# A change to a kernel

A Trainium2 kernel in raw Bass. Each change is traced through the code before it is run; then its result is given, and at the end why.

## The inputs

From the reference program:

~~~python
kernel_name = 'mk_seq_postln_d1_jaxref_r8_e687d2'
_drawn_inputs = setup_inputs
def setup_inputs(seed: int=0):
    np.random.seed(seed)
    _w = jnp.asarray
    def _L0_attn_setup():
        import jax, jax.numpy as jnp
        import numpy as np
        DIM = 128
        HEADS = 16
        HEAD_DIM = DIM // HEADS
        FEAT = 32
        B, N = (4, 512)
        def _elu1(x):
            return jnp.where(x > 0, x + 1.0, jnp.exp(x))
        key = jax.random.key(seed)
        k_x, k_qkv, k_proj, k_wo, k_bo = jax.random.split(key, 5)
        x = jax.random.normal(k_x, (B, N, DIM), dtype=jnp.float32)
        w_qkv = jax.random.normal(k_qkv, (DIM, 3 * DIM), dtype=jnp.float32) * (1.0 / np.sqrt(DIM))
        proj_matrix = jax.random.normal(k_proj, (HEADS, HEAD_DIM, FEAT), dtype=jnp.float32) * (1.0 / np.sqrt(HEAD_DIM))
        w_out = jax.random.normal(k_wo, (DIM, DIM), dtype=jnp.float32) * (1.0 / np.sqrt(DIM))
        b_out = jax.random.normal(k_bo, (DIM,), dtype=jnp.float32) * 0.01
        return {'x': x, 'w_qkv': w_qkv, 'proj_matrix': proj_matrix, 'w_out': w_out, 'b_out': b_out}
    _L0_attn_in = _L0_attn_setup()
    def _L0_ffn_setup():
        import jax, jax.numpy as jnp
        import numpy as np
        B, S, H, F, E = (4, 256, 128, 512, 8)
        key = jax.random.key(seed)
        ks = jax.random.split(key, 8)
        s = 1.0 / np.sqrt(H)
        sf = 1.0 / np.sqrt(F)
        return {'x': jax.random.normal(ks[0], (B, S, H), jnp.float32), 'wr': jax.random.uniform(ks[1], (H, E), jnp.float32, -s, s), 'br': jax.random.uniform(ks[2], (E,), jnp.float32, -s, s), 'w1': jax.random.uniform(ks[3], (E, H, F), jnp.float32, -s, s), 'b1': jax.random.uniform(ks[4], (E, F), jnp.float32, -s, s), 'w2': jax.random.uniform(ks[5], (E, F, H), jnp.float32, -sf, sf), 'b2': jax.random.uniform(ks[6], (E, H), jnp.float32, -sf, sf)}
    _L0_ffn_in = _L0_ffn_setup()
    _d = {'L0_attn_x': _L0_attn_in['x'], 'L0_attn_w_qkv': _L0_attn_in['w_qkv'], 'L0_attn_proj_matrix': _L0_attn_in['proj_matrix'], 'L0_attn_w_out': _L0_attn_in['w_out'], 'L0_attn_b_out': _L0_attn_in['b_out'], 'L0_ffn_wr': _L0_ffn_in['wr'], 'L0_ffn_br': _L0_ffn_in['br'], 'L0_ffn_w1': _L0_ffn_in['w1'], 'L0_ffn_b1': _L0_ffn_in['b1'], 'L0_ffn_w2': _L0_ffn_in['w2'], 'L0_ffn_b2': _L0_ffn_in['b2']}
    _x0 = _d['L0_attn_x']
    _d['L0_attn_x'] = jax.random.normal(jax.random.fold_in(jax.random.key(seed), 1), (4, 1024, 128), dtype=_x0.dtype)
    del _x0
    return _d
def setup_inputs(seed=0):
    import zlib
    import numpy as np
    out = dict(_drawn_inputs(seed))
    spreads = {}
    factors = {'L0_ffn_b1': 3.144}
    for name, (base, spread) in spreads.items():
        noise = np.random.default_rng([zlib.crc32(name.encode()), seed]).standard_normal(out[name].shape)
        drawn = base * np.exp(spread * noise) if base else spread * noise
        out[name] = jnp.asarray(drawn.astype(out[name].dtype))
    for name, factor in factors.items():
        out[name] = (out[name] * factor).astype(out[name].dtype)
    return out
~~~

## The kernel

This version passes the check below. Parts that the changes do not touch are left out, as marked.

~~~python
from contextlib import ExitStack
import concourse.bass as bass
from concourse import mybir
F32 = mybir.dt.float32
F32R = mybir.dt.float32r
BF16 = mybir.dt.bfloat16
I32 = mybir.dt.int32
U32 = mybir.dt.uint32
ALU = mybir.AluOpType
ACT = mybir.ActivationFunctionType
AX = mybir.AxisListType
ENG = mybir.EngineType
P = 128
LN_EPS = 1e-5
DEN_EPS = 1e-8
def build(nc, x, w_qkv, proj, w_out, b_out, wr, br, w1, b1, w2, b2, out):
    B, N, D = x.shape
    H, HD, F = proj.shape
    E, _, FF = w1.shape
    T = B * N // P
    TB = N // P
    GT = 4
    G = T // GT
    NF = H * F
    C = NF // P
    HC = H // C
    CD = HC * HD
    FC = FF // P
    NT = T + E - 1
    CAP = B * N + P
# ... lines 31 to 34 left out
    out_rows = out.rearrange("b n d -> (b n) d")
    x_groups = x_rows.rearrange("(g i p) d -> g p i d", i=GT, p=P)
    sorted_rows = nc.dram_tensor("sorted_rows", [E * CAP, RW], F32, kind="Internal").ap()
    ctx = ExitStack()
    with ctx:
        def sb(name, shape, dt=F32):
            return ctx.enter_context(nc.sbuf_tensor(name, shape, dt))
        def sem(name):
            return ctx.enter_context(nc.semaphore(name))
        pair = [ctx.enter_context(nc.psum_tensor(f"pair{i}", [P, 1024], F32)) for i in range(3)]
        bank = [pair[i // 2][:, (i % 2) * 512:(i % 2 + 1) * 512] for i in range(6)]
        bank += [ctx.enter_context(nc.psum_tensor(f"bank{i}", [P, 512], F32)) for i in range(6, 8)]
        ident = sb("ident", [P, P])
        before = sb("before", [P, P], BF16)
# ... lines 49 to 55 left out
        wkv_part = sb("wkv_part", [P, 2, NF + D], F32R)
        block_mask = sb("block_mask", [P, 2 * D])
        ones_kv = sb("ones_kv", [P, CD])
        den_eps = sb("den_eps", [P, 1])
        zero = sb("zero", [P, 1])
        wout_sb = sb("wout_sb", [P, D])
# ... lines 62 to 71 stand in the diff
        VB = 4
        xr = sb("xr", [P, 2, GT, D])
        xT_all = sb("xT_all", [P, 2, T * P], F32R)
        kfeat = sb("kfeat", [P, 2, NF])
        vals = sb("vals", [P, VB, D])
        kvT = sb("kvT", [P, 2 * D])
        kv_diag = sb("kv_diag", [P, B * 2 * D])
        QB = 3
        XR = 4
        xg = sb("xg", [P, 2, GT, D])
        qexp = sb("qexp", [P, QB, 512])
        qfeat = sb("qfeat", [P, 2, C, 512])
# ... lines 84 to 113 left out
        tile_no = sb("tile_no", [1, NT])
        past = sb("past", [1, NT, E - 1])
        past_jump = sb("past_jump", [1, NT, E - 1])
        t_expert = sb("t_expert", [1, NT])
        t_jump = sb("t_jump", [1, NT])
        t_row = sb("t_row", [1, NT])
# ... lines 120 to 143 stand in the diff
        w_turned = sem("w_turned")
        w_turn_kept = sem("w_turn_kept")
        proj_ready = sem("proj_ready")
        w_feat_pre = sem("w_feat_pre")
        w_high = sem("w_high")
        w_low = sem("w_low")
        x_loaded = [sem("x_loaded0"), sem("x_loaded1")]
        x_turned = sem("x_turned")
# ... lines 152 to 170 left out
        attn_pre = sem("attn_pre")
# ... lines 172 to 193 left out
        row_ready = sem("row_ready")
        pick_ready = sem("pick_ready")
        next_ready = sem("next_ready")
        dest_ready = sem("dest_ready")
        scattered = [sem(f"scattered{i}") for i in range(XR)]
        tab_step = sem("tab_step")
# ... lines 200 to 214 stand in the diff
        ve3_ready = sem("ve3_ready")
# ... lines 216 to 222 stand in the diff
        def offset(eng, kind, table, t, most):
            if t == 0:
                eng.wait_ge(tab_step, TAB_A)
            if t == NA:
                eng.wait_ge(tab_step, TAB_A + TAB_B)
            return nc.values_load(table[0:1, t:t + 1], engines=(kind,), min_val=0, max_val=most,
                                  skip_runtime_bounds_check_because="made on the chip from counts that add up")
        def product(out, weights, moving, spans, stop=True):
            for w, m in ((0, 0), (0, 1), (1, 0)):
                for to, of in spans:
                    last = nc.tensor.matmul(out[:, to], weights[:, w, :], moving[:, m, of], start=(w + m == 0), stop=(w == 1))
            return last
        HALF = NF // 2
        kv_spans = [(slice(0, HALF), slice(0, HALF)), (slice(512, 512 + HALF + D), slice(HALF, NF + D))]
        keys = [pair[i][:, :].rearrange("p (a f) -> p a f", a=2)[:, :, 0:HALF] for i in range(3)]
        values = [pair[i][:, 512 + HALF:512 + HALF + D] for i in range(3)]
        kvT_part = [pair[i][:, HALF:512] for i in range(3)]
        kv_bank, xT_bank = bank[6], bank[7]
# ... lines 241 to 252 stand in the diff
        ORDER, t = [], -2
        for s in range(G + 4):
            ORDER.append(("group", s))
# ... lines 256 to 262 stand in the diff
        @block.sync
        def _(sp):
            sp.dma_start(wqkv_sb[:, :], w_qkv).then_inc(const_in, 16)
            sp.dma_start(proj_sb[:, :], proj.rearrange("h d f -> (h d) f")).then_inc(const_in, 16)
            sp.dma_start(xr[:, 0, :, :], x_groups[0]).then_inc(x_loaded[0], 16)
            sp.dma_start(xr[:, 1, :, :], x_groups[1]).then_inc(x_loaded[1], 16)
            sp.dma_start(wout_sb[:, :], w_out).then_inc(const_in, 16)
# ... lines 270 to 298 stand in the diff
                load_rows(t)
            sp.wait_ge(tab_step, TAB_A + 1)
            sp.wait_ge(pool_consts, 1)
            for e in range(E):
                at = sp.value_load(pad_at[0:1, e:e + 1], min_val=0, max_val=E * CAP - P)
                sp.dma_start(sorted_rows[bass.ds(at, P), :], pad_rows[:, :]).then_inc(padded, 16)
            sp.wait_ge(padded, 16 * E)
            for i in range(XR):
                sp.wait_ge(scattered[i], 16 * GT * G // XR)
# ... lines 308 to 310 left out
        def _(pool):
            g_ = nc.gpsimd
            g_.memset(ident[:, :], 1.0).then_inc(zeroed, 1)
            g_.memset(before[:, :], 1.0).then_inc(zeroed, 1)
            g_.memset(head_mask[:, :], 1.0).then_inc(zeroed, 1)
# ... lines 316 to 319 left out
            g_.memset(block_mask[:, :], 1.0).then_inc(zeroed, 1)
            g_.memset(onehot[:, :, :], 0.0)
            g_.memset(minus_half[:, :], -0.5)
            g_.memset(x1[:, :, :, :], 0.0).then_inc(zeroed, 1)
            g_.memset(pad_rows[:, :], 0.0).then_inc(zeroed, 1)
# ... lines 325 to 333 left out
            g_.affine_select(out=block_mask[:, :], in_=block_mask[:, :], compare_op=ALU.is_ge, fill=0.0, base=0,
                             pattern=[[0, 2 * C], [-F, HC], [0, HD]], channel_multiplier=1).then_inc(zeroed, 1)
            pool.wait_ge(zeroed, 8)
            g_.affine_select(out=head_mask[:, :], in_=head_mask[:, :], compare_op=ALU.is_ge, fill=0.0, base=HD - 1,
                             pattern=[[HD, H]], channel_multiplier=-1)
            g_.affine_select(out=block_mask[:, :], in_=block_mask[:, :], compare_op=ALU.is_ge, fill=0.0, base=F - 1,
                             pattern=[[0, 2 * C], [F, HC], [0, HD]], channel_multiplier=-1)
            g_.iota(expert_no[:, :], pattern=[[1, E]], base=0, channel_multiplier=0, allow_small_or_imprecise_dtypes=True)
            g_.iota(region[:, :], pattern=[[CAP, E]], base=0, channel_multiplier=0, allow_small_or_imprecise_dtypes=True)
# ... lines 343 to 355 stand in the diff
                    pool.wait_ge(const_in, 16 * 6)
                pool.wait_ge(xg_loaded[par], 16 * (g // 2 + 1))
                g_.tensor_tensor(xg[:, par, :, :], xg[:, par, :, :],
                                 bout_sb[:, :].unsqueeze(1).to_broadcast([P, GT, D]), ALU.add).then_inc(xb_done, 1)
            def inverse_deviation(g):
                par = g % 2
                pool.wait_ge(ve_ready, g + 1)
                reach(pool, x1_ready, g - 1)
                g_.tensor_tensor(rstd[:, par, :], var_eps[:, par, :], minus_half[:, :], ALU.pow).then_inc(rstd_ready, 1)
            def token_numbers(g):
                ring = g % XR
                if g >= XR:
                    pool.wait_ge(scattered[ring], 16 * GT * (g // XR))
                g_.iota(x1[:, ring, :, D:D + 1].bitcast(I32), pattern=[[P, GT], [0, 1]], base=g * GT * P,
                        channel_multiplier=1).then_inc(number_ready, 1)
            def scatter(g, tiles):
                ring = g % XR
# ... lines 373 to 375 left out
                for i in tiles:
                    g_.indirect_dma_start(out=sorted_rows, out_offset=bass.IndirectOffsetOnAxis(ap=dest[:, ring, i:i + 1], axis=0),
                                          in_=x1[:, ring, i, :], in_offset=None).then_inc(scattered[ring], 16)
            def group_step(s):
                if 0 <= s - 2 < G:
                    token_numbers(s - 2)
                    inverse_deviation(s - 2)
                if 0 <= s - 4 < G:
                    scatter(s - 4, range(GT))
# ... lines 385 to 402 stand in the diff
                else:
                    tile_step(s)
            for i in range(NY):
                pool.wait_ge(stored[i], 16 * len(range(i, NT, NY)))
        @block.tensor
        def _(pe):
            mm = nc.tensor.matmul
            pe.wait_ge(pool_consts, 1)
# ... lines 411 to 416 stand in the diff
                mm(bank[1 + i][:, :], wT[:, i, :], proj_diag[:, :, :].rearrange("p h f -> p (h f)"),
                   start=True, stop=True).then_inc(w_feat_pre, 1)
            pe.wait_ge(w_high, 3)
            pe.wait_ge(w_low, 3)
            def turn(t):
                b = t // TB
                pe.wait_ge(x_loaded[(t // GT) % 2], 16 * (b + 1))
                reach(pe, xT_low, t)
                nc.tensor.transpose(xT_bank[:, 0:P], xr[:, (t // GT) % 2, t % GT, :], ident[:, :]).then_inc(x_turned, 1)
            def keys_values(t):
# ... lines 427 to 430 left out
                product(pair[t % 3], xT_all[:, :, t * P:(t + 1) * P], wkv_part, kv_spans).then_inc(kv_pre, 1)
            def add_kv(t):
# ... lines 433 to 437 left out
                for a in range(2):
                    for k in range(C):
                        heads = slice(k * CD, (k + 1) * CD)
                        last = mm(kv_bank[heads, a * P:(a + 1) * P], ones_kv[:, :] if a else vals[:, t % VB, heads],
                                  kfeat[:, t % 2, k * P:(k + 1) * P],
                                  start=(t % TB == 0 and a == 0), stop=(t % TB == TB - 1), skip_group_check=True)
                last.then_inc(kv_added, 1)
            def turn_kv(b):
                pe.wait_ge(kvT_kept, b + 1)
                pe.wait_ge(k_done, min((b + 1) * TB + 2, T))
                for a in range(2):
                    last = nc.tensor.transpose(kvT_part[kvT_pair(b)][:, a * P:(a + 1) * P], kvT[:, a * P:(a + 1) * P], ident[:, :])
                last.then_inc(kvT_turned, 1)
# ... lines 451 to 459 left out
            def q_chunk(g, k):
                n = g * C + k
                reach(pe, q_done, n - QB + 1)
                product(q_bank[n % QB], wq_part[:, :, k * P:(k + 1) * P], xT_all[:, :, g * 512:(g + 1) * 512],
                        [(slice(0, 512), slice(0, 512))]).then_inc(q_pre, 1)
            def attend(g):
# ... lines 466 to 469 left out
                for a in range(2):
                    for k in range(C):
                        heads = slice(k * CD, (k + 1) * CD)
                        at = (b * 2 + a) * D + k * CD
                        last = mm((den_bank, num_bank)[a == 0][heads, :], kv_diag[:, at:at + CD], qfeat[:, g % 2, k, :],
                                  start=True, stop=True, skip_group_check=True)
                last.then_inc(attn_pre, 1)
            def project(g):
                pe.wait_ge(attnT_ready, g + 1)
                reach(pe, res_ready, g)
                for i in range(GT):
                    last = mm(o_bank[:, i * P:(i + 1) * P], attnT[:, g % 2, i * P:(i + 1) * P], wout_sb[:, :],
                              start=True, stop=True)
                last.then_inc(out_pre, 1)
            def turn_x1(g):
                pe.wait_ge(x1_ready, g + 1)
                reach(pe, x1T_ready, g)
                for i in range(GT):
                    last = nc.tensor.transpose(t2_bank[:, i * P:(i + 1) * P], x1[:, g % XR, i, 0:D], ident[:, :])
                last.then_inc(x1_turned, 1)
            def scores(g):
                pe.wait_ge(x1T_ready, g + 1)
                reach(pe, next_ready, g)
                for i in range(GT):
                    last = mm(s_bank[:, i * E:(i + 1) * E], x1T[:, g % 2, i * P:(i + 1) * P], wr_sb[:, :],
                              start=True, stop=True)
                last.then_inc(score_pre, 1)
            def ranks(g):
# ... lines 498 to 500 left out
                for i in range(GT):
                    last = mm(s_bank[:, 64 + (i + 1) * E:64 + (GT + 1) * E], ones_bf[:, :],
                              onehot[:, i:i + 1, :].to_broadcast([P, GT - i, E]), start=False, stop=(i == GT - 1))
                last.then_inc(rank_pre, 1)
            def group_step(s):
# ... lines 506 to 514 left out
                if 0 <= s - 2 < G:
                    project(s - 2)
                if 0 <= s - 1 < G:
                    attend(s - 1)
                if 0 <= s - 3 < G:
                    scores(s - 3)
                if s < G:
                    q_chunk(s, 3)
            w_at = {}
# ... lines 524 to 555 stand in the diff
                    turn(s + 2)
                if 0 <= s + 1 < NT:
                    up(s + 1)
# ... lines 559 to 567 stand in the diff
                else:
                    tile_step(s)
        @block.scalar
        def _(act):
            a_ = nc.scalar
            a_.preload_act_table_set("natural_log_exp_and_others")
            act.wait_ge(w_turned, 2)
            a_.copy(wT[:, :, :].rearrange("p a b -> p (a b)"), bank[0][:, 0:2 * P]).then_inc(w_turn_kept, 1)
            a_.copy(wkv_part[:, 0, NF:NF + D], wqkv_sb[:, 2 * D:3 * D]).then_inc(w_high, 1)
            for i in (1, 0):
                act.wait_ge(w_feat_pre, 2 - i)
                a_.copy((wq_part, wkv_part)[i][:, 0, 0:NF], bank[1 + i][:, :]).then_inc(w_high, 1)
            act.wait_ge(pool_consts, 1)
            def keep_xT(t):
                act.wait_ge(x_turned, t + 1)
                a_.copy(xT_all[:, 0, t * P:(t + 1) * P], xT_bank[:, 0:P]).then_inc(xT_high, 1)
            def exp_keys(t):
# ... lines 585 to 587 left out
                if t % 2:
                    a_.activation(e, keys[t % 3], ACT.Relu, bias=zero[:, :], scale=-1.0).then_inc(k_neg, 1)
                    act.wait_ge(k_neg, t // 2 + 1)
                    a_.activation(kexp[:, t % 3, :], kexp[:, t % 3, :], ACT.Exp, bias=zero[:, :], scale=-1.0).then_inc(k_exp, 1)
                else:
                    a_.activation(e, keys[t % 3], ACT.Exp).then_inc(k_exp, 1)
            def keep_values(t):
                reach(act, kv_added, t - VB + 1)
                a_.copy(vals[:, t % VB, :], values[t % 3]).then_inc(v_ready, 1)
            def keep_kvT(b):
                act.wait_ge(kv_added, (b + 1) * TB)
                reach(act, kvT_turned, b)
                a_.copy(kvT[:, :], kv_bank[:, 0:2 * P]).then_inc(kvT_kept, 1)
# ... lines 601 to 608 left out
            def exp_q(g, k):
# ... lines 610 to 612 left out
                if k in BY_RELU:
                    a_.activation(qexp[:, n % QB, :], q_bank[n % QB][:, :], ACT.Relu, bias=zero[:, :], scale=-1.0).then_inc(q_neg, 1)
                    act.wait_ge(q_neg, g * len(BY_RELU) + BY_RELU.index(k) + 1)
                    a_.activation(qexp[:, n % QB, :], qexp[:, n % QB, :], ACT.Exp, bias=zero[:, :], scale=-1.0).then_inc(q_exp, 1)
                else:
                    a_.activation(qexp[:, n % QB, :], q_bank[n % QB][:, :], ACT.Exp).then_inc(q_exp, 1)
            def inverse(g):
                act.wait_ge(attn_pre, g + 1)
                reach(act, rden_ready, g - 1)
                a_.activation(den_inv[:, g % 2, :], den_bank[:, :], ACT.Ln, bias=den_eps[:, :]).then_inc(log_ready, 1)
                act.wait_ge(log_ready, g + 1)
                a_.activation(den_inv[:, g % 2, :], den_inv[:, g % 2, :], ACT.Exp, bias=zero[:, :], scale=-1.0).then_inc(inv_ready, 1)
            def layer_norm(g):
                par = g % 2
                act.wait_ge(shift_ready, g + 1)
                act.wait_ge(number_ready, g + 1)
                for i in range(GT):
                    last = a_.activation(x1[:, g % XR, i, 0:D], res[:, par, i, :], ACT.Identity,
                                         bias=shift[:, par, i:i + 1], scale=rstd[:, par, i:i + 1])
                last.then_inc(x1_ready, 1)
            def keep_x1T(g):
                act.wait_ge(x1_turned, g + 1)
                reach(act, score_pre, g - 1)
                a_.copy(x1T[:, g % 2, :], t2_bank[:, :]).then_inc(x1T_ready, 1)
            def group_step(s):
# ... lines 638 to 640 left out
                if 0 <= s - 3 < G:
                    keep_x1T(s - 3)
                if s < G:
                    exp_q(s, 2)
                if 0 <= s - 1 < G:
                    inverse(s - 1)
                if s < G:
# ... lines 648 to 671 stand in the diff
                else:
                    tile_step(s)
        @block.vector
        def _(dve):
            v = nc.vector
            dve.wait_ge(pool_consts, 1)
# ... lines 678 to 683 stand in the diff
            for i in (1, 0):
                dve.wait_ge(w_high, 3 - i)
                part = (wq_part, wkv_part)[i]
                v.tensor_tensor(part[:, 1, 0:NF], bank[1 + i][:, :], part[:, 0, 0:NF].bitcast(F32), ALU.subtract).then_inc(w_low, 1)
            def low_part(t):
                dve.wait_ge(xT_high, t + 1)
                v.tensor_tensor(xT_all[:, 1, t * P:(t + 1) * P], xT_bank[:, 0:P], xT_all[:, 0, t * P:(t + 1) * P].bitcast(F32),
                                ALU.subtract).then_inc(xT_low, 1)
            def features(t):
# ... lines 693 to 702 left out
                if t % 2:
                    v.scalar_tensor_tensor(f, k, 0.0, e, ALU.max, ALU.add).then_inc(k_done, 1)
                else:
                    v.scalar_tensor_tensor(f, k, 1.0, e, ALU.add, ALU.max).then_inc(k_done, 1)
            def keep_kv(b):
                dve.wait_ge(kvT_turned, b + 1)
                v.tensor_tensor(kv_diag[:, b * 2 * D:(b + 1) * 2 * D], kvT_part[kvT_pair(b)], block_mask[:, :],
                                ALU.mult).then_inc(kv_kept, 1)
# ... lines 711 to 716 left out
            def q_features(g, k):
# ... lines 718 to 720 left out
                if k in BY_RELU:
                    v.scalar_tensor_tensor(qfeat[:, g % 2, k, :], q_bank[n % QB][:, :], 0.0, qexp[:, n % QB, :],
                                           ALU.max, ALU.add).then_inc(q_done, 1)
                else:
                    v.tensor_scalar(qexp[:, n % QB, :], qexp[:, n % QB, :], 1.0, None, ALU.min).then_inc(q_min, 1)
                    dve.wait_ge(q_min, g * (C - len(BY_RELU)) + k // 2 + 1)
                    v.scalar_tensor_tensor(qfeat[:, g % 2, k, :], q_bank[n % QB][:, :], 1.0, qexp[:, n % QB, :],
                                           ALU.add, ALU.max).then_inc(q_done, 1)
            def normalise_attn(g):
                dve.wait_ge(inv_ready, g + 1)
                v.scalar_tensor_tensor(newton[:, :], den_bank[:, :], DEN_EPS, den_inv[:, g % 2, :],
                                       ALU.add, ALU.mult).then_inc(newton_ready, 1)
                dve.wait_ge(newton_ready, g + 1)
                v.scalar_tensor_tensor(newton[:, :], newton[:, :], 2.0, den_inv[:, g % 2, :],
                                       ALU.subtract, ALU.mult).then_inc(rden_ready, 1)
                dve.wait_ge(rden_ready, g + 1)
                reach(dve, out_pre, g - 1)
                v.scalar_tensor_tensor(attnT[:, g % 2, :], num_bank[:, :], -1.0, newton[:, :],
                                       ALU.mult, ALU.mult).then_inc(attnT_ready, 1)
            def residual(g):
                par = g % 2
# ... lines 742 to 744 left out
                v.tensor_tensor(res[:, par, :, :], o_bank[:, :].rearrange("p (i d) -> p i d", i=GT), xg[:, par, :, :],
                                ALU.add).then_inc(res_ready, 1)
                dve.wait_ge(res_ready, g + 1)
                for i in range(GT):
                    last = v.bn_stats(stats[:, i, :], res[:, par, i, :])
                last.then_inc(stats_ready, 1)
                dve.wait_ge(stats_ready, g + 1)
                for i in range(GT):
                    last = v.bn_aggr(mean_var[:, par, i, :], stats[:, i, :])
                last.then_inc(mv_ready, 1)
                dve.wait_ge(mv_ready, g + 1)
                v.tensor_scalar(var_eps[:, par, :], mean_var[:, par, :, 1], LN_EPS, None, ALU.add).then_inc(ve_ready, 1)
            def shift_of(g):
                par = g % 2
                dve.wait_ge(rstd_ready, g + 1)
                reach(dve, x1_ready, g - 1)
                v.scalar_tensor_tensor(shift[:, par, :], mean_var[:, par, :, 0], -1.0, rstd[:, par, :],
                                       ALU.mult, ALU.mult).then_inc(shift_ready, 1)
            def route(g):
                dve.wait_ge(score_pre, g + 1)
                v.tensor_tensor(score[:, :, :], s_bank[:, 0:GT * E].rearrange("p (i e) -> p i e", e=E),
                                br_sb[:, :].unsqueeze(1).to_broadcast([P, GT, E]), ALU.add).then_inc(score_ready, 1)
                dve.wait_ge(score_ready, g + 1)
                for i in range(GT):
                    last = v.max(top[:, i, :], score[:, i, :])
                last.then_inc(top_ready, 1)
                dve.wait_ge(top_ready, g + 1)
                for i in range(GT):
                    last = v.max_index(top_at[:, i, :], top[:, i, :], score[:, i, :])
                last.then_inc(top_at_ready, 1)
                dve.wait_ge(top_at_ready, g + 1)
                v.tensor_tensor(onehot[:, 0:GT, :], expert_no[:, :].unsqueeze(1).to_broadcast([P, GT, E]),
                                top_at[:, :, 0:1].to_broadcast([P, GT, E]), ALU.is_equal).then_inc(onehot_ready, 1)
            def rows(g):
                ring = g % XR
# ... lines 780 to 783 left out
                v.tensor_tensor(row_of[:, :, :], slots[:, 0:GT, :], next_row[:, :].unsqueeze(1).to_broadcast([P, GT, E]),
                                ALU.add).then_inc(row_ready, 1)
                dve.wait_ge(row_ready, g + 1)
                v.tensor_tensor(next_row[:, :], slots[:, GT, :], next_row[:, :], ALU.add).then_inc(next_ready, 1)
                v.tensor_tensor(row_pick[:, :, :], row_of[:, :, :], onehot[:, 0:GT, :], ALU.mult).then_inc(pick_ready, 1)
                dve.wait_ge(pick_ready, g + 1)
                if g >= XR:
                    dve.wait_ge(scattered[ring], 16 * GT * (g // XR))
                with nc.allow_low_precision(reason="row numbers are exact integers"):
                    v.tensor_reduce(dest[:, ring, :], row_pick[:, :, :], AX.X, ALU.add).then_inc(dest_ready, 1)
# ... lines 794 to 811 left out
            def then(ins):
                done[0] += 1
                ins.then_inc(tab_step, 1)
                dve.wait_ge(tab_step, done[0])
# ... lines 816 to 820 left out
            def experts_of_tiles(lo, hi):
                tiles, n = slice(lo, hi), hi - lo
                then(v.tensor_tensor(past[:, tiles, :], tile_no[:, tiles].unsqueeze(2).to_broadcast([1, n, E - 1]),
                                     tiles_end[:, 1:E].unsqueeze(1).to_broadcast([1, n, E - 1]), ALU.is_ge))
                then(v.tensor_reduce(t_expert[:, tiles], past[:, tiles, :], AX.X, ALU.add))
                then(v.tensor_tensor(past_jump[:, tiles, :], past[:, tiles, :],
                                     jump[:, :].unsqueeze(1).to_broadcast([1, n, E - 1]), ALU.mult))
                then(v.tensor_reduce(t_jump[:, tiles], past_jump[:, tiles, :], AX.X, ALU.add))
                then(v.scalar_tensor_tensor(t_row[:, tiles], tile_no[:, tiles], float(P), t_jump[:, tiles], ALU.mult, ALU.add))
# ... lines 830 to 836 stand in the diff
                then(v.tensor_tensor_scan(tiles_end[:, 1:E + 1], ones_e[:, :], tiles_f[:, :], 0.0, ALU.mult, ALU.add))
                then(v.tensor_scalar(tiles_end[:, :], tiles_end[:, :], float(NA), None, ALU.min))
                then(v.tensor_tensor(first_tiles[:, :], tiles_end[:, 1:E + 1], tiles_end[:, 0:E], ALU.subtract))
                then(v.tensor_scalar(jump[:, :], first_tiles[:, 0:E - 1], -float(P), float(CAP), ALU.mult, ALU.add))
                experts_of_tiles(0, NA)
                then(v.tensor_copy(row_tab[:, 0:NA], t_row[:, 0:NA]))
                weights_of_tiles(0, NA)
                assert done[0] == TAB_A
            def last_tables_counts():
                dve.wait_ge(next_ready, G)
                then(v.tensor_copy(pad_at[:, :], next_row[0:1, :]))
                tiles_of_experts(P - 1)
                then(v.tensor_tensor(left[:, :], tiles_f[:, :], first_tiles[:, :], ALU.subtract))
                then(v.tensor_tensor_scan(tiles_end[:, 1:E + 1], ones_e[:, :], left[:, :], float(NA), ALU.mult, ALU.add))
                then(v.tensor_tensor(kept[:, :], tiles_f[:, 0:E - 1], first_tiles[:, 1:E], ALU.subtract))
            def last_tables_experts():
                then(v.tensor_scalar(jump[:, :], kept[:, :], -float(P), float(CAP), ALU.mult, ALU.add))
                then(v.tensor_scalar(base[:, :], first_tiles[:, 0:1], -float(NA), float(P), ALU.add, ALU.mult))
                experts_of_tiles(NA, NT)
            def last_tables_rows():
                then(v.tensor_scalar(row_tab[:, NA:NT], t_row[:, NA:NT], base[:, :], next_row[0:1, E - 1:E], ALU.add, ALU.min))
# ... lines 858 to 897 stand in the diff
                    if s == GA + 3:
                        first_tables()
                else:
                    tile_step(s)
                    if s in MORE_TABLES:
                        (last_tables_counts, last_tables_experts, last_tables_rows)[s - MORE_TABLES[0]]()
# ... lines 904 to 924 left out
~~~

## The check

Each version is built for the chip and then run in the instruction-level simulator with its race detector on. The run must end, and the outputs must be finite and agree with the reference within bounds. A version can fail by a data race, a semaphore race, a deadlock, NaN or inf, wrong values, a read of memory that it has not written, or a refusal by the build. The simulator fills memory that was never written with NaN and refuses most reads of bytes that still belong to an earlier tile.

## Change 1, to the kernel above

~~~diff
--- before.py
+++ after.py
@@ -62,10 +62,12 @@
         bout_sb = sb("bout_sb", [P, D])
         wr_sb = sb("wr_sb", [P, E])
         br_sb = sb("br_sb", [P, E])
-        w1_raw = sb("w1_raw", [P, 2, FF])
-        w1_part = sb("w1_part", [P, 2, E * FF], F32R)
+        WB = 6
+        w1_slot = sb("w1_slot", [P, WB, FF])
         w2_sb = sb("w2_sb", [P, E * FF])
-        b12_sb = sb("b12_sb", [P, E * (FF + D)])
+        b1_rows = sb("b1_rows", [E * FC, P])
+        b1_cols = sb("b1_cols", [P, E * FC])
+        b2_sb = sb("b2_sb", [P, E * D])
         minus_half = sb("minus_half", [P, GT])
         expert_no = sb("expert_no", [P, E])
         region = sb("region", [P, E])
@@ -120,24 +122,27 @@
         pad_at = sb("pad_at", [1, E], I32)
         row_tab = sb("row_tab", [1, NT], I32)
         w_tab = sb("w_tab", [1, NT], I32)
+        c_tab = sb("c_tab", [1, NT], I32)
         b_tab = sb("b_tab", [1, NT], I32)
         pad_rows = sb("pad_rows", [P, RW])
         XS = 12
         NY = 4
         xs = sb("xs", [P, XS, RW])
-        xsT = sb("xsT", [P, 2, 2, P], F32R)
-        res3 = sb("res3", [P, 2, D])
+        RB = 4
+        NP = (NT + 1) // 2
+        xsT = sb("xsT", [P, 2, P])
+        res3 = sb("res3", [P, RB, D])
         stats3 = sb("stats3", [P, 6])
-        mv3 = sb("mv3", [P, 2, 2])
-        ve3 = sb("ve3", [P, 2, 1])
-        rstd3 = sb("rstd3", [P, 2, 1])
-        shift3 = sb("shift3", [P, 2, 1])
+        mv3 = sb("mv3", [P, RB, 2])
+        ve3 = sb("ve3", [P, 2, 2])
+        rstd3 = sb("rstd3", [P, 2, 2])
         yx = sb("yx", [P, 2, D])
         y = sb("y", [P, NY, D])
         const_in = sem("const_in")
-        w1_loaded = [sem("w1_loaded0"), sem("w1_loaded1")]
-        w1_high = sem("w1_high")
-        w1_ready = sem("w1_ready")
+        w1_loaded = [sem(f"w1_loaded{i}") for i in range(WB)]
+        b1_in = sem("b1_in")
+        b1_turned = sem("b1_turned")
+        b1_ready = sem("b1_ready")
         ffn_in = sem("ffn_in")
         zeroed = sem("zeroed")
         pool_consts = sem("pool_consts")
@@ -200,15 +205,11 @@
         padded = sem("padded")
         xs_loaded = [sem(f"xs_loaded{i}") for i in range(XS)]
         xs_turned = sem("xs_turned")
-        xsT_high = sem("xsT_high")
-        xsT_low = sem("xsT_low")
+        xsT_ready = sem("xsT_ready")
         hid_pre = sem("hid_pre")
-        hid_ready = sem("hid_ready")
-        hid_turned = sem("hid_turned")
         hT_ready = sem("hT_ready")
         y_pre = sem("y_pre")
         yx_ready = sem("yx_ready")
-        shift3_ready = sem("shift3_ready")
         res3_ready = sem("res3_ready")
         stats3_ready = sem("stats3_ready")
         mv3_ready = sem("mv3_ready")
@@ -216,7 +217,7 @@
         rstd3_ready = sem("rstd3_ready")
         y_ready = sem("y_ready")
         stored = [sem(f"stored{i}") for i in range(NY)]
-        TAB_A, TAB_B = 16, 18
+        TAB_A, TAB_B = 17, 19
         def reach(eng, s, count):
             if not isinstance(count, int) or count > 0:
                 eng.wait_ge(s, count)
@@ -241,12 +242,12 @@
         def kvT_pair(b):
             return ((b + 1) * TB + 4) % 3 if b < B - 1 else 2
         kexp = qexp
-        hid, hT = qfeat[:, 0, 0:2, :], qfeat[:, 0, 2:4, :]
+        hT = qfeat[:, 0, 2:4, :]
         q_bank = [bank[0], bank[1], bank[2]]
         num_bank, den_bank = bank[3], bank[4]
         o_bank, t2_bank, s_bank = bank[5], bank[6], bank[7]
         BY_RELU = (0, 2)
-        xs_bank, h_bank, hT_bank, y_bank = bank[0], [bank[1], bank[2]], bank[3], bank[4]
+        xs_bank, h_bank, y_bank = bank[0], [bank[1], bank[2]], [bank[3], bank[4]]
         GA = 5
         NA = -((E * (P - 1) - GA * GT * P) // P)
         TILE_STEPS_AFTER = {G + 1: 4, G + 2: 4}
@@ -256,7 +257,7 @@
             for _ in range(TILE_STEPS_AFTER.get(s, 0)):
                 ORDER.append(("tile", t))
                 t += 1
-        ORDER += [("tile", i) for i in range(t, NT + 2)]
+        ORDER += [("tile", i) for i in range(t, NT + 3)]
         MORE_TABLES = range(t, t + 3)
         assert 0 < NA < NT and t + 4 < NA
         block = ctx.enter_context(nc.Block())
@@ -270,29 +271,28 @@
             sp.dma_start(bout_sb[:, :], b_out.rearrange("(a d) -> a d", a=1).to_broadcast([P, D])).then_inc(const_in, 16)
             sp.dma_start(wr_sb[:, :], wr).then_inc(const_in, 16)
             sp.dma_start(br_sb[:, :], br.rearrange("(a d) -> a d", a=1).to_broadcast([P, E])).then_inc(const_in, 16)
-            w1_rows = w1.rearrange("e h f -> (e h) f")
-            for i in range(2, max(G, E + 2)):
-                if i < G:
-                    sp.wait_ge(x_turned, (i - 1) * GT)
-                    sp.dma_start(xr[:, i % 2, :, :], x_groups[i]).then_inc(x_loaded[i % 2], 16)
-                if i - 2 < E:
-                    e = i - 2
-                    reach(sp, w1_ready, e - 1)
-                    sp.dma_start(w1_raw[:, e % 2, :], w1_rows[e * P:(e + 1) * P, :]).then_inc(w1_loaded[e % 2], 16)
+            sp.dma_start(b1_rows[:, :], b1.rearrange("e (c p) -> (e c) p", p=P)).then_inc(b1_in, 16)
+            for i in range(2, G):
+                sp.wait_ge(x_turned, (i - 1) * GT)
+                sp.dma_start(xr[:, i % 2, :, :], x_groups[i]).then_inc(x_loaded[i % 2], 16)
             sp.dma_start(w2_sb[:, :].rearrange("p (e c h) -> p e c h", e=E, c=FC),
                          w2.rearrange("e (c p) h -> p e c h", p=P)).then_inc(ffn_in, 16)
-            b12 = b12_sb[:, :].rearrange("p (e f) -> p e f", e=E)
-            sp.dma_start(b12[:, :, 0:FF], b1.unsqueeze(0).to_broadcast([P, E, FF])).then_inc(ffn_in, 16)
-            sp.dma_start(b12[:, :, FF:FF + D], b2.unsqueeze(0).to_broadcast([P, E, D])).then_inc(ffn_in, 16)
+            sp.dma_start(b2_sb[:, :].rearrange("p (e f) -> p e f", e=E),
+                         b2.unsqueeze(0).to_broadcast([P, E, D])).then_inc(ffn_in, 16)
             for g in range(G):
                 reach(sp, res_ready, g - 1)
                 sp.dma_start(xg[:, g % 2, :, :], x_groups[g]).then_inc(xg_loaded[g % 2], 16)
+            w1_pieces = w1.rearrange("e h (c d) -> (e h c) d", d=P)
             def load_rows(t):
                 reach(sp, xs_turned, t - XS + 1)
                 if t >= XS:
                     sp.wait_ge(stored[t % NY], 16 * ((t - XS) // NY + 1))
                 at = offset(sp, ENG.SP, row_tab, t, E * CAP - P)
                 sp.dma_start(xs[:, t % XS, :], sorted_rows[bass.ds(at, P), :]).then_inc(xs_loaded[t % XS], 16)
+                reach(sp, hid_pre, t - WB + 1)
+                at = offset(sp, ENG.SP, w_tab, t, (E - 1) * FF)
+                sp.dma_start(w1_slot[:, t % WB, :], w1_pieces[bass.ds(at, FF), :].rearrange("(p c) d -> p (c d)", c=FC)
+                             ).then_inc(w1_loaded[t % WB], 16)
             for i in range(XR):
                 sp.wait_ge(scattered[i], 16 * GT * len(range(i, GA, XR)))
             for t in range(NA):
@@ -343,13 +343,6 @@
             g_.iota(next_row[:, :], pattern=[[CAP, E]], base=0, channel_multiplier=0, allow_small_or_imprecise_dtypes=True)
             g_.iota(tile_no[:, :], pattern=[[1, NT]], base=0, channel_multiplier=0, allow_small_or_imprecise_dtypes=True)
             g_.iota(pad_rows[:, D:D + 1].bitcast(I32), pattern=[[0, 1]], base=NO_TOKEN, channel_multiplier=0).then_inc(pool_consts, 1)
-            for e in range(E):
-                units = slice(e * FF, (e + 1) * FF)
-                pool.wait_ge(w1_loaded[e % 2], 16 * (e // 2 + 1))
-                g_.tensor_copy(w1_part[:, 0, units], w1_raw[:, e % 2, :]).then_inc(w1_high, 1)
-                pool.wait_ge(w1_high, e + 1)
-                g_.tensor_tensor(w1_part[:, 1, units], w1_raw[:, e % 2, :], w1_part[:, 0, units].bitcast(F32),
-                                 ALU.subtract).then_inc(w1_ready, 1)
             def residual_base(g):
                 par = g % 2
                 if g == 0:
@@ -385,18 +378,21 @@
                 if s < G:
                     residual_base(s)
             last_token = pool.to_reg(B * N - 1)
+            def inverse_deviations(j):
+                n = min(2, NT - 2 * j)
+                pool.wait_ge(ve3_ready, j + 1)
+                reach(pool, y_ready, 2 * (j - 1))
+                g_.tensor_tensor(rstd3[:, j % 2, 0:n], ve3[:, j % 2, 0:n], minus_half[:, 0:n], ALU.pow).then_inc(rstd3_ready, 1)
+            def store(t):
+                pool.wait_ge(y_ready, t + 1)
+                g_.indirect_dma_start(out=out_rows, out_offset=bass.IndirectOffsetOnAxis(ap=xs[:, t % XS, D:D + 1].bitcast(I32), axis=0),
+                                      in_=y[:, t % NY, :], in_offset=None, bounds_check=last_token,
+                                      oob_is_err=False).then_inc(stored[t % NY], 16)
             def tile_step(s):
-                if 0 <= s - 1 < NT:
-                    t = s - 1
-                    pool.wait_ge(ve3_ready, t + 1)
-                    reach(pool, y_ready, t - 1)
-                    g_.tensor_tensor(rstd3[:, t % 2, :], ve3[:, t % 2, :], minus_half[:, 0:1], ALU.pow).then_inc(rstd3_ready, 1)
-                if s >= 2:
-                    t = s - 2
-                    pool.wait_ge(y_ready, t + 1)
-                    g_.indirect_dma_start(out=out_rows, out_offset=bass.IndirectOffsetOnAxis(ap=xs[:, t % XS, D:D + 1].bitcast(I32), axis=0),
-                                          in_=y[:, t % NY, :], in_offset=None, bounds_check=last_token,
-                                          oob_is_err=False).then_inc(stored[t % NY], 16)
+                if 0 <= s < NT and (s % 2 == 1 or s == NT - 1):
+                    inverse_deviations(s // 2)
+                if 0 <= s - 3 < NT:
+                    store(s - 3)
             for kind, s in ORDER:
                 if kind == "group":
                     group_step(s)
@@ -411,6 +407,8 @@
             pe.wait_ge(const_in, 16 * 6)
             for i in range(2):
                 nc.tensor.transpose(bank[0][:, i * P:(i + 1) * P], wqkv_sb[:, i * D:(i + 1) * D], ident[:, :]).then_inc(w_turned, 1)
+            pe.wait_ge(b1_in, 16)
+            nc.tensor.transpose(bank[3][:, 0:E * FC], b1_rows[:, :], ident[0:E * FC, 0:E * FC]).then_inc(b1_turned, 1)
             pe.wait_ge(w_turn_kept, 1)
             pe.wait_ge(proj_ready, 1)
             for i in (1, 0):
@@ -524,32 +522,27 @@
             def weights_of(t):
                 w_at[t] = offset(pe, ENG.PE, w_tab, t, (E - 1) * FF)
                 if t == 0:
-                    pe.wait_ge(ffn_in, 16 * 3)
-                    pe.wait_ge(w1_ready, E)
-                    pe.wait_ge(w1_high, E)
+                    pe.wait_ge(ffn_in, 16 * 2)
             def turn(t):
                 pe.wait_ge(xs_loaded[t % XS], 16 * (t // XS + 1))
-                reach(pe, xsT_low, t)
+                reach(pe, xsT_ready, t)
                 nc.tensor.transpose(xs_bank[:, 0:P], xs[:, t % XS, 0:D], ident[:, :]).then_inc(xs_turned, 1)
             def up(t):
-                pe.wait_ge(xsT_high, t + 1)
-                pe.wait_ge(xsT_low, t + 1)
-                reach(pe, hid_ready, t - 1)
-                product(h_bank[t % 2], xsT[:, t % 2, :, :], w1_part, [(slice(0, FF), bass.ds(w_at[t], FF))]).then_inc(hid_pre, 1)
-            def turn_hidden(t):
-                pe.wait_ge(hid_ready, t + 1)
-                reach(pe, hT_ready, t)
+                pe.wait_ge(xsT_ready, t + 1)
+                pe.wait_ge(w1_loaded[t % WB], 16 * (t // WB + 1))
+                reach(pe, hT_ready, FC * (t - 1))
+                for k in range(FC):
+                    last = mm(h_bank[t % 2][:, k * P:(k + 1) * P], w1_slot[:, t % WB, k * P:(k + 1) * P], xsT[:, t % 2, :],
+                              start=True, stop=True)
+                last.then_inc(hid_pre, 1)
+            def down(t):
                 if t == 0:
                     pe.wait_ge(attnT_ready, G)
+                reach(pe, yx_ready, t - 1)
                 for k in range(FC):
-                    last = nc.tensor.transpose(hT_bank[:, k * P:(k + 1) * P], hid[:, t % 2, k * P:(k + 1) * P], ident[:, :])
-                last.then_inc(hid_turned, 1)
-            def down(t):
-                pe.wait_ge(hT_ready, t + 1)
-                reach(pe, yx_ready, t)
-                for k in range(FC):
-                    last = mm(y_bank[:, 0:D], hT[:, t % 2, k * P:(k + 1) * P], w2_sb[:, bass.ds(w_at[t] + k * D, D)],
-                              start=(k == 0), stop=(k == FC - 1))
+                    pe.wait_ge(hT_ready, FC * t + k + 1)
+                    last = mm(y_bank[t % 2][:, 0:D], hT[:, t % 2, k * P:(k + 1) * P],
+                              w2_sb[:, bass.ds(w_at[t] + k * D, D)], start=(k == 0), stop=(k == FC - 1))
                 last.then_inc(y_pre, 1)
             def tile_step(s):
                 if s + 2 < NT:
@@ -559,9 +552,7 @@
                 if s + 2 < NT:
                     weights_of(s + 2)
                 if 0 <= s < NT:
-                    turn_hidden(s)
-                if 0 <= s - 1 < NT:
-                    down(s - 1)
+                    down(s)
             for kind, s in ORDER:
                 if kind == "group":
                     group_step(s)
@@ -648,24 +639,24 @@
                     exp_q(s, 3)
                 if 0 <= s - 2 < G:
                     layer_norm(s - 2)
+            c_at = {}
             def tile_step(s):
                 if s + 2 < NT:
                     t = s + 2
                     act.wait_ge(xs_turned, t + 1)
                     reach(act, hid_pre, t - 1)
-                    a_.copy(xsT[:, t % 2, 0, :], xs_bank[:, 0:P]).then_inc(xsT_high, 1)
-                if 0 <= s < NT:
-                    t = s
-                    act.wait_ge(hid_turned, t + 1)
+                    a_.copy(xsT[:, t % 2, :], xs_bank[:, 0:P]).then_inc(xsT_ready, 1)
+                    c_at[t] = offset(act, ENG.Activation, c_tab, t, (E - 1) * FC)
+                if 0 <= s + 1 < NT:
+                    t = s + 1
+                    if t == 0:
+                        act.wait_ge(b1_ready, 1)
+                        act.wait_ge(attn_pre, G)
                     reach(act, y_pre, t - 1)
-                    a_.activation(hT[:, t % 2, :], hT_bank[:, :], ACT.Gelu).then_inc(hT_ready, 1)
-                if s >= 2:
-                    t = s - 2
-                    act.wait_ge(shift3_ready, t + 1)
-                    if t >= NY:
-                        act.wait_ge(stored[t % NY], 16 * (t // NY))
-                    a_.activation(y[:, t % NY, :], res3[:, t % 2, :], ACT.Identity, bias=shift3[:, t % 2, :],
-                                  scale=rstd3[:, t % 2, :]).then_inc(y_ready, 1)
+                    act.wait_ge(hid_pre, t + 1)
+                    for k in range(FC):
+                        a_.activation(hT[:, t % 2, k * P:(k + 1) * P], h_bank[t % 2][:, k * P:(k + 1) * P], ACT.Gelu,
+                                      bias=b1_cols[:, bass.ds(c_at[t] + k, 1)]).then_inc(hT_ready, 1)
             for kind, s in ORDER:
                 if kind == "group":
                     group_step(s)
@@ -678,6 +669,8 @@
             dve.wait_ge(const_in, 16 * 6)
             v.tensor_tensor(proj_diag[:, :, :], proj_sb[:, :].unsqueeze(1).to_broadcast([P, H, F]),
                             head_mask[:, :].unsqueeze(2).to_broadcast([P, H, F]), ALU.mult).then_inc(proj_ready, 1)
+            dve.wait_ge(b1_turned, 1)
+            v.tensor_copy(b1_cols[:, :], bank[3][:, 0:E * FC]).then_inc(b1_ready, 1)
             dve.wait_ge(w_high, 1)
             v.tensor_tensor(wkv_part[:, 1, NF:NF + D], wqkv_sb[:, 2 * D:3 * D], wkv_part[:, 0, NF:NF + D].bitcast(F32),
                             ALU.subtract).then_inc(w_low, 1)
@@ -830,7 +823,8 @@
             def weights_of_tiles(lo, hi):
                 tiles = slice(lo, hi)
                 then(v.tensor_scalar(w_tab[:, tiles], t_expert[:, tiles], float(FF), None, ALU.mult))
-                then(v.tensor_scalar(b_tab[:, tiles], t_expert[:, tiles], float(FF + D), None, ALU.mult))
+                then(v.tensor_scalar(b_tab[:, tiles], t_expert[:, tiles], float(D), None, ALU.mult))
+                then(v.tensor_scalar(c_tab[:, tiles], t_expert[:, tiles], float(FC), None, ALU.mult))
             def first_tables():
                 dve.wait_ge(next_ready, GA)
                 tiles_of_experts(0)
@@ -858,40 +852,40 @@
                 weights_of_tiles(NA, NT)
                 assert done[0] == TAB_A + TAB_B
             b_at = {}
+            def residual_of_tile(t):
+                par, ring = t % 2, t % RB
+                dve.wait_ge(y_pre, t + 1)
+                v.tensor_tensor(yx[:, par, :], y_bank[par][:, 0:D], xs[:, t % XS, 0:D], ALU.add).then_inc(yx_ready, 1)
+                dve.wait_ge(yx_ready, t + 1)
+                v.tensor_tensor(res3[:, ring, :], yx[:, par, :], b2_sb[:, bass.ds(b_at[t], D)], ALU.add).then_inc(res3_ready, 1)
+                dve.wait_ge(res3_ready, t + 1)
+                v.bn_stats(stats3[:, :], res3[:, ring, :]).then_inc(stats3_ready, 1)
+                dve.wait_ge(stats3_ready, t + 1)
+                v.bn_aggr(mv3[:, ring, :], stats3[:, :]).then_inc(mv3_ready, 1)
+                if par or t == NT - 1:
+                    j, n = t // 2, par + 1
+                    dve.wait_ge(mv3_ready, t + 1)
+                    reach(dve, rstd3_ready, j - 1)
+                    v.tensor_scalar(ve3[:, j % 2, 0:n], mv3[:, ring + 1 - n:ring + 1, 1], LN_EPS, None, ALU.add).then_inc(ve3_ready, 1)
+            def normalise_tile(t):
+                ring = t % RB
+                dve.wait_ge(rstd3_ready, t // 2 + 1)
+                if t >= NY:
+                    dve.wait_ge(stored[t % NY], 16 * (t // NY))
+                v.tensor_scalar(y[:, t % NY, :], res3[:, ring, :], mv3[:, ring, 0:1], rstd3[:, t // 2 % 2, t % 2:t % 2 + 1],
+                                ALU.subtract, ALU.mult).then_inc(y_ready, 1)
             def tile_step(s):
                 if s + 2 < NT:
-                    t = s + 2
-                    dve.wait_ge(xsT_high, t + 1)
-                    reach(dve, hid_pre, t - 1)
-                    v.tensor_tensor(xsT[:, t % 2, 1, :], xs_bank[:, 0:P], xsT[:, t % 2, 0, :].bitcast(F32),
-                                    ALU.subtract).then_inc(xsT_low, 1)
-                if 0 <= s + 1 < NT:
-                    t = s + 1
-                    dve.wait_ge(hid_pre, t + 1)
-                    reach(dve, hid_turned, t - 1)
-                    v.tensor_tensor(hid[:, t % 2, :], h_bank[t % 2][:, :], b12_sb[:, bass.ds(b_at[t], FF)], ALU.add).then_inc(hid_ready, 1)
-                if s + 2 < NT:
                     if s + 2 == 0:
-                        dve.wait_ge(ffn_in, 16 * 3)
-                    b_at[s + 2] = offset(dve, ENG.DVE, b_tab, s + 2, (E - 1) * (FF + D))
-                if 0 <= s - 2 < NT:
-                    t = s - 2
-                    dve.wait_ge(rstd3_ready, t + 1)
-                    v.scalar_tensor_tensor(shift3[:, t % 2, :], mv3[:, t % 2, 0:1], -1.0, rstd3[:, t % 2, :],
-                                           ALU.mult, ALU.mult).then_inc(shift3_ready, 1)
-                if 0 <= s - 1 < NT:
-                    t, par = s - 1, (s - 1) % 2
-                    dve.wait_ge(y_pre, t + 1)
-                    v.tensor_tensor(yx[:, par, :], y_bank[:, 0:D], xs[:, t % XS, 0:D], ALU.add).then_inc(yx_ready, 1)
-                    dve.wait_ge(yx_ready, t + 1)
-                    reach(dve, y_ready, t - 1)
-                    v.tensor_tensor(res3[:, par, :], yx[:, par, :], b12_sb[:, bass.ds(b_at[t] + FF, D)], ALU.add).then_inc(res3_ready, 1)
-                    dve.wait_ge(res3_ready, t + 1)
-                    v.bn_stats(stats3[:, :], res3[:, par, :]).then_inc(stats3_ready, 1)
-                    dve.wait_ge(stats3_ready, t + 1)
-                    v.bn_aggr(mv3[:, par, :], stats3[:, :]).then_inc(mv3_ready, 1)
-                    dve.wait_ge(mv3_ready, t + 1)
-                    v.tensor_scalar(ve3[:, par, :], mv3[:, par, 1:2], LN_EPS, None, ALU.add).then_inc(ve3_ready, 1)
+                        dve.wait_ge(ffn_in, 16 * 2)
+                    b_at[s + 2] = offset(dve, ENG.DVE, b_tab, s + 2, (E - 1) * D)
+                if 0 <= s < NT:
+                    residual_of_tile(s)
+                if 2 <= s < NT and s % 2 == 0:
+                    normalise_tile(s - 2)
+                    normalise_tile(s - 1)
+                if s == NT:
+                    normalise_tile(s - 1)
             for kind, s in ORDER:
                 if kind == "group":
                     group_step(s)
~~~

### Trace

1. Hunks in order.
- Buffers: `w1_raw`, `w1_part`, `b12_sb` go; `w1_slot` [128,6,512], `b1_rows` [32,128], `b1_cols` [128,32], `b2_sb` come.
- `c_tab`, `RB`=4, `xsT` fp32; `res3`, `mv3` four deep; `ve3`, `rstd3` per pair; semaphores `w1_loaded[6]`, `b1_in`, `b1_turned`, `b1_ready`.
- `xsT_ready` replaces `xsT_high/low`; `hid_ready`, `hid_turned`, `shift3_ready` go.
- `TAB_A, TAB_B` = 17, 19.
- `hid` goes; `y_bank` = banks 3, 4.
- `ORDER` ends at `NT + 2`.
- SP: `b1_rows` load, `ffn_in` twice, a per-tile `w1` load.
- Pool: `w1` split removed; rstd per pair; `store(s - 3)`.
- PE: `b1` transpose into bank 3; new `up`, `down(s)`.
- ACT: Gelu from `h_bank` with a register-offset bias.
- DVE: `b1_cols` copy, `c_tab`, `residual_of_tile`, `normalise_tile`.

2. Numbers. T=32, G=8, FC=4, NT=39. NA = -((1016-2560)//128) = 13. `ORDER`: groups 0..9, tiles -2..1, group 10, tiles 2..5, group 11, tiles 6..41. `MORE_TABLES` = 6, 7, 8. One `then` is added to `weights_of_tiles`, which each table set calls once: 16→17, 18→19. The last set counts 4+7+4=15 printed steps plus `tiles_of_experts` (left out); the first counts 4+5+1+3=13 plus the same, so the difference of 2 matches. `reach(sp, tab_step, TAB_A + 1)` still means `pad_at`.

3. Who fills `b1_cols`? The DMA raises `b1_in` to 16; PE transposes [32,128] with `ident[0:32, 0:32]` after `pool_consts`; row (e c), column p lands as `b1_cols[p, e*4+c]` = b1[e, c*128+p]. `c_tab` = 4e, plus k: correct. Bank 3 is also `pair[1]` columns 512:1024, first written by `product(pair[1])` at t=1, after `pe.wait_ge(w_low, 3)`. Those increments belong to DVE instructions queued behind the copy; the Trainium skill, page "PSUM — Partial Sum Buffer", calls the VectorE queue strict FIFO. The Gelu read is held by `act.wait_ge(b1_ready, 1)`.

4. The `w1` load. Row (e h c) = e*512 + h*4 + c; `at` = 512e; partition p gets w1[e, p, :]. Slot t%6 is overwritten after `hid_pre >= t-5`, meaning `up(t-6)` is done. `up(t)` waits `16 * (t // WB + 1)` on the slot's own semaphore, with one DMA in flight. Can SP block the pipeline? `load_rows(6)` needs `up(0)` (PE step -1), which needs no tile load past tile 1. `load_rows(12)` needs `stored[0] >= 16` (Pool step 3) and `hid_pre >= 7` (PE step 5, needing no tile load past tile 7). PE turns tile 12 at step 10. The SP then waits `TAB_A + 1` (DVE after step 6); tile 13 is needed at PE step 11. No cycle there.

5. Math. `up`: lhsT = w1[h, f-chunk], rhs = xsT[h, token], giving [f, token] in `h_bank` columns k*128; each matmul has `start=True`, nothing accumulates. `down`: lhsT = hT[f, token], rhs `w2_sb` at 512e + 128k, matching layout (e c h). All operands fp32; precision is no worse than the three-term split.

6. `xs_bank`, `xsT`. `turn(t)` waits `xsT_ready >= t`; the ACT copy is the only reader left. The copy waits `xs_turned >= t+1` and `hid_pre >= t-1` (`up(t-2)` has read the slot). Closed.

7. `h_bank`, `hT`. `up(t)` waits `hT_ready >= 4(t-1)`: all Gelus of t-2. For t=38: 148 of 156. Gelu(t) waits `y_pre >= t-1` (`down(t-2)` has read `hT`). `down(t)` waits 4t+k+1 per chunk. Banks 1, 2 were `q_bank`; the last `q_features` ended before `attend(7)` in group step 8, which `attn_pre >= 8` covers for ACT. `hT` aliases `qfeat[:, 0]`, last read by `attend(6)`: `act.wait_ge(attn_pre, G)` closes it. Is G reachable? `attend(7)` runs at s=8, before the tile steps.

8. `y_bank`. `down(0)` writes bank 3 (`num_bank`) after `attnT_ready >= 8`; `normalise_attn(7)`, which reads both banks, has its `den_bank` reads ahead of that increment through `rden_ready`, and `inverse(7)` through `inv_ready`. PE must already pass `project(7)` with that count in group 9. `down(t)` waits `yx_ready >= t-1`, the read of tile t-2 in the same bank. DVE reads after `y_pre >= t+1`, while PE writes the other bank.

9. Cycle test, step s. PE: `turn(s+2)`, `up(s+1)`, `down(s)`. ACT: copy(s+2) needs `turn(s+2)` and `up(s)`; Gelu(s+1) needs `up(s+1)`, `down(s-1)`. `up(s+1)` needs copy(s+1) and Gelu(s-1), earlier ACT steps; `down(s)` needs Gelu(s) from ACT step s-1 and `yx(s-2)`. All point backwards. ACT's `offset` at t=13 (step 11) waits 36, reached after DVE step 8.

10. Pair normalisation. DVE makes `ve3(j)` at t=1,3,…,37 (j=0..18) and t=38 (j=19, n=1, `mv3[:, 2:3, 1]`). For t=3: `mv3[:, 2:4, 1]`. Pool runs `inverse_deviations` at s=1,3,…,37,38: j=0..19. Normalising: s=2 gives 0,1; s=38 gives 36,37; s=39 gives 38. All 39 are covered, and `y_ready` counts in tile order. Pool j waits `y_ready >= 2(j-1)`, tiles through 2j-3, the readers of slot j%2; j=19 needs 36, reached at DVE step 36. `ve3` overwrite waits `rstd3_ready >= j-1`. At DVE step 38, `ve3(19)` waits 18 (Pool step 35), then `normalise(36)` waits 19 (Pool step 37). Tile 38 reads `rstd3[:, 1, 0:1]`, written with n=1.

11. Stores against normalising. `normalise(t)` waits `stored[t%4] >= 16*(t//4)`, i.e. `store(t-4)` at Pool step t-1. DVE step 6: `normalise(4)` needs `store(0)` (Pool step 3), `normalise(5)` needs `store(1)` (Pool step 4); Pool step 5 needs `ve3(2)` from DVE step 5. Pool step s needs `y_ready >= s-2`: step 4 needs 2 (DVE step 2), step 5 needs 3 (DVE step 4). `store(38)` runs at s=41, the last step. No cycle; group steps in between depend on no later place in `ORDER`.

12. Removed wait `reach(dve, y_ready, t - 1)`. Does `residual_of_tile(4)` overwrite `res3[:, 0]` and `mv3[:, 0]` before `normalise(0)` has read them? `normalise(0)` is in step 2. Step 3's `yx` add follows on the same FIFO queue and DVE waits `yx_ready >= 4` on it, then on `res3_ready`, `stats3_ready`. For tile t the reader is always at least one such step back: tile 5 against `normalise(1)`, tile 6 against step 4. For t≥4 odd or even a waited later DVE instruction lies between. `yx[par]` is rewritten after `res3_ready` was waited; `normalise` reads `mv3` after `rstd3_ready`, downstream of `mv3_ready`.

13. Legality and space. `b2_sb` offset 128e, after `ffn_in >= 32`. SBUF shrinks: 4+32+20 KiB removed, about 12+4+1.6 added. New forms include a [128,1] bias at a register offset and `values_load` on `ENG.Activation`; SP now loads two values per tile and ACT one. The Trainium skill does not say how many registers exist or whether such a bias is accepted, so no failure follows from the printed lines.

14. Weighing. No certain fault was found. The riskiest new accesses are the Gelu write into `qfeat`, closed by `act.wait_ge(attn_pre, G)`, and the `res3` ring reuse, closed by queue order plus the `yx_ready` wait. The remaining risk is a refusal of the register-offset bias or register pressure. The forecast is a pass.

Verdict before the run: it passes the check (chance of passing: 66 in 100).

### Result

The version passed the check. It also gave the right result on a Trainium2 chip.

## Why change 1 passed

A near version failed with a data race:

~~~text
PsumBankConflict: PSUM bank conflict (core 0): Activation READ(pair0) and the earlier PE WRITE(pair0) both use PSUM bank 1, partitions 0-31, and nothing orders them: the earlier instruction is PE instruction #777 and engine Activation is only synchronized with PE instructions through #774.
Prior Instruction I-2423 :  PE Matmult out=[dt.float32@pair0_set+896:[[1024, 128], [1, 128]]] in=[dt.float32@xsT_set:[[256, 128], [1, 128]], dt.float32@w1_slot_set+384:[[3072, 128], [1, 128]]] start_tensor_calc=True stop_tensor_calc=True tile_size=(128, 128) tile_position=(0, 0)  update:S[hid_pre]++1
[cut]
~~~

From that version to this one:

~~~diff
--- before.py
+++ after.py
@@ -248,5 +248,5 @@
         o_bank, t2_bank, s_bank = bank[5], bank[6], bank[7]
         BY_RELU = (0, 2)
-        xs_bank, h_bank, y_bank = bank[0], [bank[1], bank[2]], bank[4]
+        xs_bank, h_bank, y_bank = bank[0], [bank[1], bank[2]], [bank[3], bank[4]]
         GA = 5
         NA = -((E * (P - 1) - GA * GT * P) // P)
@@ -290,5 +290,5 @@
                 at = offset(sp, ENG.SP, row_tab, t, E * CAP - P)
                 sp.dma_start(xs[:, t % XS, :], sorted_rows[bass.ds(at, P), :]).then_inc(xs_loaded[t % XS], 16)
-                reach(sp, hid_pre, FC * (t - WB + 1))
+                reach(sp, hid_pre, t - WB + 1)
                 at = offset(sp, ENG.SP, w_tab, t, (E - 1) * FF)
                 sp.dma_start(w1_slot[:, t % WB, :], w1_pieces[bass.ds(at, FF), :].rearrange("(p c) d -> p (c d)", c=FC)
@@ -533,6 +533,7 @@
                 reach(pe, hT_ready, FC * (t - 1))
                 for k in range(FC):
-                    mm(h_bank[t % 2][:, k * P:(k + 1) * P], w1_slot[:, t % WB, k * P:(k + 1) * P], xsT[:, t % 2, :],
-                       start=True, stop=True).then_inc(hid_pre, 1)
+                    last = mm(h_bank[t % 2][:, k * P:(k + 1) * P], w1_slot[:, t % WB, k * P:(k + 1) * P], xsT[:, t % 2, :],
+                              start=True, stop=True)
+                last.then_inc(hid_pre, 1)
             def down(t):
                 if t == 0:
@@ -541,5 +542,5 @@
                 for k in range(FC):
                     pe.wait_ge(hT_ready, FC * t + k + 1)
-                    last = mm(y_bank[:, (t % 2) * D:(t % 2 + 1) * D], hT[:, t % 2, k * P:(k + 1) * P],
+                    last = mm(y_bank[t % 2][:, 0:D], hT[:, t % 2, k * P:(k + 1) * P],
                               w2_sb[:, bass.ds(w_at[t] + k * D, D)], start=(k == 0), stop=(k == FC - 1))
                 last.then_inc(y_pre, 1)
@@ -644,5 +645,5 @@
                     t = s + 2
                     act.wait_ge(xs_turned, t + 1)
-                    reach(act, hid_pre, FC * (t - 1))
+                    reach(act, hid_pre, t - 1)
                     a_.copy(xsT[:, t % 2, :], xs_bank[:, 0:P]).then_inc(xsT_ready, 1)
                     c_at[t] = offset(act, ENG.Activation, c_tab, t, (E - 1) * FC)
@@ -653,6 +654,6 @@
                         act.wait_ge(attn_pre, G)
                     reach(act, y_pre, t - 1)
+                    act.wait_ge(hid_pre, t + 1)
                     for k in range(FC):
-                        act.wait_ge(hid_pre, FC * t + k + 1)
                         a_.activation(hT[:, t % 2, k * P:(k + 1) * P], h_bank[t % 2][:, k * P:(k + 1) * P], ACT.Gelu,
                                       bias=b1_cols[:, bass.ds(c_at[t] + k, 1)]).then_inc(hT_ready, 1)
@@ -855,5 +856,5 @@
                 par, ring = t % 2, t % RB
                 dve.wait_ge(y_pre, t + 1)
-                v.tensor_tensor(yx[:, par, :], y_bank[:, par * D:(par + 1) * D], xs[:, t % XS, 0:D], ALU.add).then_inc(yx_ready, 1)
+                v.tensor_tensor(yx[:, par, :], y_bank[par][:, 0:D], xs[:, t % XS, 0:D], ALU.add).then_inc(yx_ready, 1)
                 dve.wait_ge(yx_ready, t + 1)
                 v.tensor_tensor(res3[:, ring, :], yx[:, par, :], b2_sb[:, bass.ds(b_at[t], D)], ALU.add).then_inc(res3_ready, 1)
~~~

The tightest place is the hand-over of `h_bank[t % 2]` from `up` to Gelu. Its four 128-column chunks fill one bank (512 fp32). The rule is in the Trainium skill, page "PSUM — Partial Sum Buffer": two engines on one bank × quadrant collide even at disjoint columns, so the guard goes by bank. Here `last.then_inc(hid_pre, 1)` fires on the fourth matmul, matmuls complete in program order, and `act.wait_ge(hid_pre, t + 1)` stands before the first Gelu.

The near version incremented per matmul and waited `FC * t + k + 1`, so the first Gelu could read while three matmuls still wrote. The message agrees. I-2423 writes `pair0_set+896` = 512 + 3·128, chunk k=3 of bank 1, with weights at `w1_slot_set+384`. It is PE #777, while Activation is synchronized through #774, three earlier, so the read is likely chunk 0 of tile 0.

The SP and `xsT` waits only follow the new count of one increment per tile. The reverse direction is held by `reach(pe, hT_ready, FC * (t - 1))`. The near version also kept both `y_bank` halves in bank 4, where `down(t)` could overlap VectorE's read of tile t-1 (not run to that point). Banks 3 and 4 separate them. Before the change, VectorE waited `hid_pre >= t + 1` on the whole `product`.

The trace in hindsight. The forecast was right. Steps 7 and 8 decided it, but step 7 checked only the reuse of `h_bank`. It never quoted `act.wait_ge(hid_pre, t + 1)` as a bank guard, and step 14 named other accesses as riskiest.

Step 2: "`reach(sp, tab_step, TAB_A + 1)`" is misquoted; the code has `sp.wait_ge(tab_step, TAB_A + 1)`. Step 7: "the last `q_features` ended before `attend(7)`" rests on the left-out waits of `attend`. Step 2's count rests on the left-out `tiles_of_experts`. The result settles the doubts of step 13: the build accepted the register-offset bias and the added register loads, and the chip run was right.

To carry over. When several matmuls write column chunks of one PSUM bank × quadrant and another engine reads them, check that the reader waits for the last of these matmuls that is not itself held behind the read, not for its own chunk. Double-buffered PSUM outputs, where one is written while another engine reads the other, need separate banks or quadrants, not column halves of one bank.
